# A change to a kernel

A Trainium2 kernel in raw Bass. Each change is traced through the code before it is run; then its result is given, and at the end why.

## The inputs

The reference program's inputs, by name, type and shape:

~~~text
x: float32 [1, 512, 512]
ctx_1024: float32 [1, 8192, 512]
itok_BxS_0_4095: int32 [1, 512]
itok_BxS2_1_4095: int32 [1, 8192]
L0_xattn_W_q: float32 [512, 512]
L0_xattn_b_q: float32 [512]
L0_xattn_W_kv: float32 [512, 1024]
L0_xattn_b_kv: float32 [1024]
L0_xattn_W_o: float32 [512, 512]
L0_xattn_b_o: float32 [512]
L0_attn_w_qkv: float32 [512, 1536]
L0_attn_w_o: float32 [512, 512]
L0_attn_log_scale: float32 [16]
L0_ffn_router_w: float32 [32, 512]
L0_ffn_router_bias: float32 [32]
L0_ffn_gate_w: float32 [32, 128, 512]
L0_ffn_up_w: float32 [32, 128, 512]
L0_ffn_down_w: float32 [32, 512, 128]
L0_ffn_sgate_w: float32 [512, 512]
L0_ffn_sup_w: float32 [512, 512]
L0_ffn_sdown_w: float32 [512, 512]
~~~

## The kernel

This version passes the check below. Parts that the changes do not touch are left out, as marked.

~~~python
import math
from contextlib import ExitStack
import concourse.bass as bass
from concourse import mybir
F32 = mybir.dt.float32
F32R = mybir.dt.float32r
I32 = mybir.dt.int32
ALU = mybir.AluOpType
ACT = mybir.ActivationFunctionType
AX = mybir.AxisListType.X
T = 512
D = 512
NKEY = 8192
NCH = 16
NE = 36
SCALE = 1.0 / math.sqrt(32.0)
EPS = 1e-5
MAGIC = 12582912.0
INV2PI = 0.15915494309189535
P2A = 6.28125
P2B = 0.0019350051879882812
P2C = 3.019915981956753e-07
HALF_PI = 1.5707963267948966
NEG = -1.0e30
class Engine:
    def __init__(self, e, sem):
        self.e, self.sem, self.n, self.seen = e, sem, 0, {}
    def wait(self, *marks):
        for m in marks:
            if m is None:
                continue
            if isinstance(m, list):
                self.wait(*m)
                continue
            sem, value = m
            if self.seen.get(id(sem), 0) < value:
                self.e.wait_ge(sem, value)
                self.seen[id(sem)] = value
    def sig(self, ins):
        self.n += 1
        ins.then_inc(self.sem, 1)
        return (self.sem, self.n)
    def last(self):
        return (self.sem, self.n) if self.n else None
class Lane:
    def __init__(self, sem):
        self.sem, self.n = sem, 0
    def dma(self, q, out, in_):
        out, in_ = (a.bitcast(F32) if a.dtype == F32R else a for a in (out, in_))
        q.e.dma_start(out, in_).then_inc(self.sem, 16)
        self.n += 16
        return (self.sem, self.n)
def build(nc, A, out):
    top = ExitStack()
    with top:
        def sem(name):
            return top.enter_context(nc.semaphore(name))
        PE = Engine(nc.tensor, sem("pe_done"))
        DV = Engine(nc.vector, sem("dve_done"))
        AC = Engine(nc.scalar, sem("act_done"))
        PL = Engine(nc.gpsimd, sem("pool_done"))
        SP = Engine(nc.sync, sem("sp_done"))
        lanes = []
        def lane(name):
            lanes.append(Lane(sem(name)))
            return lanes[-1]
        def stack():
            st = ExitStack()
            def sb(name, shape, dt=F32):
                return st.enter_context(nc.sbuf_tensor(name, shape, dt))
            return st, sb
        def barrier():
            marks = [x.last() for x in (PE, DV, AC, PL)] + [(l.sem, l.n) for l in lanes if l.n]
            for x in (PE, DV, AC, PL, SP):
                x.wait(marks)
        def split(src, hi, lo, ready, free=None, lo_engine=None):
            AC.wait(ready, free)
            m = AC.sig(nc.scalar.copy(hi, src))
            x = lo_engine or DV
            x.wait(ready, free, m)
            return x.sig(x.e.tensor_tensor(lo, src, hi.bitcast(F32), ALU.subtract))
        def mm3(o, lh, ll, rh, rl, nk, first=True, last=True, between=None):
            for k in range(nk):
                nc.tensor.matmul(o, lh(k), rh(k), start=first and k == 0, stop=False)
                nc.tensor.matmul(o, lh(k), rl(k), start=False, stop=False)
                ins = nc.tensor.matmul(o, ll(k), rh(k), start=False, stop=last and k == nk - 1)
                if between and k < nk - 1:
                    between()
            return ins
# ... lines 90 to 96 stand in the diff
        ident = sbp("ident", [128, 128])
        cst = sbp("cst", [128, 48])
        ones = sbp("ones", [128, 32])
        X = sbp("X", [128, 4, 512])
        st6 = sbp("st6", [128, 4, 6])
# ... lines 102 to 107 stand in the diff
        l_w = lane("l_w")
        t_const = l_c.dma(SP, ident[:, :], A["c_ident"])
# ... lines 110 to 115 stand in the diff
            for t in range(4):
                m = DV.sig(nc.vector.bn_stats(st6[:, t, :], src[:, t, :]))
            DV.wait(m)
            for t in range(4):
                m = DV.sig(nc.vector.bn_aggr(mv[:, t, :], st6[:, t, :]))
            AC.wait(m, t_eps)
            m = AC.sig(nc.scalar.activation(rstd[:, :], mv[:, :, 1], ACT.Sqrt, bias=epst[:, 0:1]))
            DV.wait(m)
            m = DV.sig(nc.vector.reciprocal(rstd[:, :], rstd[:, :]))
            DV.wait(m, free)
            norm = []
            for t in range(4):
                norm.append(DV.sig(nc.vector.tensor_scalar(xn[:, t, :], src[:, t, :], mv[:, t, 0:1], rstd[:, t:t + 1],
                                                           ALU.subtract, ALU.mult)))
            return transpose_split(lambda t, c: xn[:, t, c * 128:(c + 1) * 128], hT, lT, norm, free)
        def transpose_split(blk, hT, lT, ready, free=None):
            PE.wait(ready, t_const, free)
            tr = []
            for c in range(4):
                for t in range(4):
                    ins = nc.tensor.transpose(PS[:, c, t * 128:(t + 1) * 128], blk(t, c), ident[:, :])
                tr.append(PE.sig(ins))
            done = []
            for c in range(4):
# ... lines 140 to 155 stand in the diff
                m_ = ln.dma(q, dst[32 * i:32 * i + 32, :, :],
                            qscr[w_].rearrange("(p h) g n -> p (h g n)", h=4))
            return m_
        p0, sb0 = stack()
        wq = sb0("wq", [128, 4, 512])
        wqh = sb0("wqh", [128, 4, 512], F32R)
        wql = sb0("wql", [128, 4, 512], F32R)
        wkv = sb0("wkv", [128, 4, 1024])
# ... lines 164 to 171 left out
        t_wq = l_w.dma(SP, wq[:, :, :], A["wq"].rearrange("(k p) n -> p k n", p=128))
        tp = None
        for b in range(8):
            tp = l_b.dma(AC, posi[16 * b:16 * b + 16, 0:1024],
                         A["pos_k"][0:1, b * 1024:(b + 1) * 1024].to_broadcast([16, 1024]))
        tp = l_b.dma(AC, posi[:, 1024:1536], A["pos_q"].to_broadcast([128, 512]))
        t_wq = l_w.dma(SP, wkv[:, :, :], A["wkv"].rearrange("(k p) n -> p k n", p=128))
        def sincos(a, n_, r, cosv, sinv, ready):
            done = []
            for shift, dst in ((0.0, sinv), (0.25, cosv)):
                DV.wait(ready, done)
                m = DV.sig(nc.vector.tensor_scalar(n_, a, INV2PI, shift, ALU.mult, ALU.add))
                DV.wait(m)
                m = DV.sig(nc.vector.tensor_scalar(n_, n_, MAGIC, MAGIC, ALU.add, ALU.subtract))
                DV.wait(m)
                m = DV.sig(nc.vector.scalar_tensor_tensor(r, n_, -P2A, a, ALU.mult, ALU.add))
                for part in (P2B, P2C):
                    DV.wait(m)
                    m = DV.sig(nc.vector.scalar_tensor_tensor(r, n_, -part, r, ALU.mult, ALU.add))
                if shift:
                    DV.wait(m)
                    m = DV.sig(nc.vector.tensor_scalar(r, r, HALF_PI, None, ALU.add))
                DV.wait(m)
                m = DV.sig(nc.vector.tensor_scalar(r, r, 3.1415925, -3.1415925, ALU.min, ALU.max))
                AC.wait(m)
                done.append(AC.sig(nc.scalar.activation(dst, r, ACT.Sin)))
            return done
# ... lines 199 to 217 left out
        for g in range(4):
            ins = mm3(PS[:, 4 + g, :], lambda k: wqh[:, k, g * 128:(g + 1) * 128], lambda k: wql[:, k, g * 128:(g + 1) * 128],
                      lambda k: xh[:, k, :], lambda k: xl[:, k, :], 4)
            m = PE.sig(ins)
            AC.wait(m)
            if g == 0:
                AC.wait(t_wqs)
            ev.append(AC.sig(nc.scalar.activation(wq[:, g, :], PS[:, 4 + g, :], ACT.Identity, bias=cst[:, 8 + g:9 + g])))
        def swap(q, ln, dst, src):
            ln.dma(q, dst[0:64, :, :], src[64:128, :, :])
            return ln.dma(q, dst[64:128, :, :], src[0:64, :, :])
# ... lines 229 to 239 left out
        for hd in range(4):
# ... lines 241 to 243 left out
        l_q = lane("l_q")
        t_qscr = write_parts(SP, l_q, (qh, ql))
        barrier()
# ... lines 247 to 267 left out
        def load_y(c):
            if c < NCH:
                SP.wait(yhm.get(c - 1), ylm.get(c - 1))
                yin[c] = l_y.dma(SP, y[0][:, :, :], A["y"][c].rearrange("p (k n) -> p k n", k=4))
        def load_cs(c):
            if c < NCH:
                SP.wait(rope_done.get(c - 2))
# ... lines 275 to 277 left out
        def split_y(c):
            if c >= NCH:
                return
            AC.wait(yin[c], k_use.get(c - 2))
            yhm[c] = AC.sig(nc.scalar.copy(yh[c % 2][:, :, :], y[0][:, :, :]))
            PL.wait(yin[c], k_use.get(c - 2), yhm[c])
            ylm[c] = PL.sig(nc.gpsimd.tensor_tensor(yl[c % 2][:, :, :], y[0][:, :, :], yh[c % 2][:, :, :].bitcast(F32),
                                                    ALU.subtract))
        def max_pair(c, i):
# ... lines 287 to 291 left out
            for t in range(2):
                qt = 2 * qp + t
                ins = nc.tensor.matmul(PS[:, 2 * b + t, :], Qbd[:, h, qt * 128:(qt + 1) * 128], kh[c % 2][:, g, :],
# ... lines 295 to 305 left out
        for c in range(NCH + 1):
            todo = [(c - 1, i) for i in range(32)] if c >= 1 else []
            kev, ropes = [], []
            if c < NCH:
# ... lines 310 to 312 left out
                for u in range(8):
# ... lines 314 to 316 left out
                    H, L = yh[c % 2], yl[c % 2]
# ... lines 318 to 320 left out
                    if u < 4:
                        ins = mm3(PS[:, 6 + b, :], lambda k: Wh[:, k, u * 128:(u + 1) * 128],
                                  lambda k: Wl[:, k, u * 128:(u + 1) * 128], lambda k: H[:, k, :], lambda k: L[:, k, :], 4,
                                  between=between)
                    else:
                        j = u - 4
                        ins = mm3(PS[:, 6 + b, :], lambda k: H[:, k, j * 128:(j + 1) * 128],
# ... lines 328 to 331 left out
                    AC.wait(m)
                    if u < 4:
                        AC.wait(rope_done.get(c - 1))
                        m = AC.sig(nc.scalar.activation(kr[:, u, :], PS[:, 6 + b, :], ACT.Identity,
                                                        bias=cst[:, 12 + u:13 + u]))
                        kev.append(m)
                    else:
                        AC.wait(v_out.get(c - 1))
# ... lines 340 to 342 left out
                    if u == 3:
                        SP.wait(kev)
                        t_sw = swap(SP, l_sw, ks, kr)
                        PL.wait(kev, csm[c])
                        cosb = cs[c % 2][:, 0, :]
                        sinb = cs[c % 2][:, 1, :]
                        PL.wait(t_sw)
                        for g in range(4):
                            a = PL.sig(nc.gpsimd.tensor_tensor(kr[:, g, :], kr[:, g, :], cosb, ALU.mult))
                            b_ = PL.sig(nc.gpsimd.tensor_tensor(ks[:, g, :], ks[:, g, :], sinb, ALU.mult))
                            PL.wait(a, b_)
                            ropes.append(PL.sig(nc.gpsimd.tensor_tensor(kr[:, g, :], kr[:, g, :], ks[:, g, :], ALU.add)))
                    between()
                SP.wait(vlast)
                v_out[c] = l_vo.dma(SP, vscr[c], vo[0][:, :, :])
                AC.wait(max_last.get(c - 2), kh_out.get(c - 2))
                for g in range(4):
                    AC.wait(ropes[g])
                    khm[c, g] = AC.sig(nc.scalar.copy(kh[c % 2][:, g, :], kr[:, g, :]))
                PL.wait(khm[c, 3], kl_out.get(c - 1))
                rope_done[c] = PL.sig(nc.gpsimd.tensor_tensor(kl[:, :, :], kr[:, :, :], kh[c % 2][:, :, :].bitcast(F32),
                                                              ALU.subtract))
                SP.wait(khm[c, 3])
                kh_out[c] = l_ko.dma(SP, kscr[:, c, 0].rearrange("g p n -> p g n"), kh[c % 2][:, :, :])
                SP.wait(rope_done[c])
                kl_out[c] = l_ko.dma(SP, kscr[:, c, 1].rearrange("g p n -> p g n"), kl[:, :, :])
                kh_out[c] = kl_out[c]
            else:
                for x in todo:
                    max_pair(*x)
# ... lines 373 to 390 stand in the diff
        m = DV.sig(nc.vector.tensor_reduce(nm[:, :, :], mpart[:, :, :, :], AX, ALU.max, negate=True))
        PE.wait(m)
        for qt in range(4):
            ins = nc.tensor.transpose(PS[0:16, 0, qt * 128:(qt + 1) * 128], nm[:, :, qt], ident[:, :])
# ... lines 395 to 402 stand in the diff
        kin, vin, qk_use, pv_use = {}, {}, {}, {}
        def load_k(n):
            if n >= NB:
                return
            g, c = n // NCH, n % NCH
            i = n % 3
            SP.wait(pv_use.get(n - 3), qk_use.get(n - 3))
            kin[n] = l_k[i].dma(SP, kp[i][0:64, :, :], kscr[g, c, 0].rearrange("(r p h) n -> r p (h n)", r=1, h=4)
# ... lines 411 to 432 stand in the diff
                if j == 2:
                    load_k(n + 2)
                PE.wait(kin[n])
                for pr in range(2):
                    b = npair % 3
                    npair += 1
                    PE.wait(spfree[b])
                    for i in range(2):
                        hd = 2 * pr + i
                        ins = nc.tensor.matmul(PS[:, 2 * b + i, :], kp[n % 3][0:97, hd, j * 128:(j + 1) * 128],
                                               Qs[0:97, 4 * hd + g, :], start=True, stop=True)
                    m = PE.sig(ins)
                    if j == 3:
                        qk_use[n] = m
                    AC.wait(m, Pfree.get(s - 4), accm.get(s - 4))
# ... lines 448 to 464 stand in the diff
                if kt == 0:
                    PE.wait(ofree)
# ... lines 467 to 644 stand in the diff
                    t_at.append(DV.sig(nc.vector.tensor_tensor(
# ... lines 646 to 666 stand in the diff
        rwl = sbm("rwl", [128, 4, 32], F32R)
        rb = sbm("rb", [128, 32])
        lg = sbm("lg", [128, 4, 32])
        sc = sbm("sc", [128, 4, 32])
        m8 = sbm("m8", [128, 4, 8])
        col = sbm("col", [128, 4, 4])
        rp = sbm("rp", [128, 4, 32])
        wT = sbm("wT", [NE, 512])
        t_rw = l_w.dma(SP, rw[:, :, :], A["router_w"].rearrange("(k p) n -> p k n", p=128))
        t_rw = l_w.dma(SP, rb[:, :], A["router_b"].to_broadcast([128, 32]))
        t_xT = layernorm_T(X, xn3, xh3, xl3, t_x)
        t_wT0 = PL.sig(nc.gpsimd.memset(wT[:, :], 1.0))
        PE.wait(split(rw[:, :, :], rwh[:, :, :], rwl[:, :, :], t_rw), t_xT)
        for t in range(4):
            ins = mm3(PS[:, 4, t * 32:(t + 1) * 32], lambda k: xh3[:, k, t * 128:(t + 1) * 128],
                      lambda k: xl3[:, k, t * 128:(t + 1) * 128], lambda k: rwh[:, k, :], lambda k: rwl[:, k, :], 4)
        m = PE.sig(ins)
        DV.wait(m)
        for t in range(4):
            m = DV.sig(nc.vector.tensor_tensor(lg[:, t, :], PS[:, 4, t * 32:(t + 1) * 32], rb[:, :], ALU.add))
        DV.wait(m)
        m = DV.sig(nc.vector.tensor_reduce(col[:, :, 0], lg[:, :, :], AX, ALU.max, negate=True))
        AC.wait(m)
        for t in range(4):
            m = AC.sig(nc.scalar.activation(sc[:, t, :], lg[:, t, :], ACT.Exp, bias=col[:, t, 0:1],
                                            accum_out=col[:, t, 1:2]))
        DV.wait(m)
        m = DV.sig(nc.vector.reciprocal(col[:, :, 2], col[:, :, 1]))
        DV.wait(m)
        for t in range(4):
            m = DV.sig(nc.vector.tensor_scalar(sc[:, t, :], sc[:, t, :], col[:, t, 2:3], None, ALU.mult))
# ... lines 698 to 701 left out
        m = DV.sig(nc.vector.tensor_reduce(col[:, :, 3], m8[:, :, 0:4], AX, ALU.add))
# ... lines 703 to 705 left out
        m = DV.sig(nc.vector.reciprocal(col[:, :, 1], col[:, :, 3]))
# ... lines 707 to 713 left out
        m = DV.sig(nc.vector.tensor_tensor(rp[:, :, :], rp[:, :, :], sc[:, :, :], ALU.mult))
        DV.wait(m)
        for t in range(4):
            m = DV.sig(nc.vector.tensor_scalar(rp[:, t, :], rp[:, t, :], col[:, t, 1:2], None, ALU.mult))
        PE.wait(m)
        for t in range(4):
            ins = nc.tensor.transpose(PS[0:32, 5, t * 128:(t + 1) * 128], rp[:, t, :], ident[:, :])
        m = PE.sig(ins)
        AC.wait(m, t_wT0)
        m = AC.sig(nc.scalar.copy(wT[0:32, :], PS[0:32, 5, :]))
# ... lines 724 to 730 stand in the diff
        sg = [sbm(f"sg{i}", [128, 512]) for i in range(2)]
# ... lines 732 to 744 stand in the diff
                es[e] = split(W[e % 3][:, :], Eh[e % 3][:, :], El[e % 3][:, :], win[e], dn.get(e - 3), PL)
        for e in range(3):
            load_e(e)
        split_e(0)
        for e in range(NE + 1):
            if e < NE:
                split_e(e + 1)
                H, L = Eh[e % 3], El[e % 3]
                PE.wait(es[e])
                marks = []
                for i in range(2):
                    PE.wait(um.get(e - 2))
                    ins = mm3(PS[:, 4 + 2 * (e % 2) + i, :],
                              lambda k: H[:, i * 512 + k * 128:i * 512 + (k + 1) * 128],
                              lambda k: L[:, i * 512 + k * 128:i * 512 + (k + 1) * 128],
                              lambda k: xh3[:, k, :], lambda k: xl3[:, k, :], 4)
                    marks.append(PE.sig(ins))
                G, U = PS[:, 4 + 2 * (e % 2), :], PS[:, 5 + 2 * (e % 2), :]
                AC.wait(marks[0], hm.get(e - 2))
                sgm[e] = AC.sig(nc.scalar.activation(sg[e % 2][:, :], G, ACT.Silu))
                DV.wait(sgm[e], marks[1], hm.get(e - 2))
                um[e] = m = DV.sig(nc.vector.tensor_tensor(hf_[e % 2][:, :], sg[e % 2][:, :], U, ALU.mult))
                DV.wait(m, win[e])
                m = DV.sig(nc.vector.tensor_tensor(hf_[e % 2][:, :], hf_[e % 2][:, :], wb[e % 3][:, :], ALU.mult))
                hm[e] = split(hf_[e % 2][:, :], hh[e % 2][:, :], hl_[e % 2][:, :], m, dn.get(e - 2))
                load_e(e + 3)
            if e >= 1:
                z = e - 1
                PE.wait(hm[z])
                H, L = Eh[z % 3][:, 1024:1536], El[z % 3][:, 1024:1536]
                for t in range(4):
                    ins = mm3(PS[:, t, :], lambda k: hh[z % 2][:, t * 128:(t + 1) * 128],
                              lambda k: hl_[z % 2][:, t * 128:(t + 1) * 128], lambda k: H, lambda k: L, 1,
                              first=z == 0, last=z == NE - 1)
                dn[z] = PE.sig(ins)
        DV.wait(dn[NE - 1])
        for t in range(4):
            m = DV.sig(nc.vector.tensor_tensor(X[:, t, :], X[:, t, :], PS[:, t, :], ALU.add))
        SP.wait(m)
# ... lines 784 to 790 stand in the diff
    import numpy as np
    import concourse.bacc as _bacc
    from concourse import mybir as _mybir
    from concourse.bass_utils import run_bass_kernel_spmd as _run
    I = {k: np.asarray(v) for k, v in inputs.items()}
    f = np.float32
    ar = {}
# ... lines 798 to 801 left out
    ar["wo_x"] = I["L0_xattn_W_o"]
    ar["b_o"] = I["L0_xattn_b_o"].reshape(1, 512)
# ... lines 804 to 809 left out
    ar["w_qkv"] = np.ascontiguousarray(I["L0_attn_w_qkv"][:, cols])
    ar["w_o"] = I["L0_attn_w_o"]
# ... lines 812 to 817 left out
    cst = np.zeros((128, 48), f)
# ... lines 819 to 838 left out
    w_e = np.empty((NE, 128, 1536), f)
# ... lines 840 to 844 left out
    feed, A = {}, {}
    for name, a in ar.items():
        a = np.ascontiguousarray(a)
        feed["in_" + name] = a
        A[name] = nc.dram_tensor("in_" + name, a.shape, _mybir.dt.from_np(a.dtype), kind="ExternalInput").ap()
# ... lines 850 to 853 left out
~~~

## The check

Each version is built for the chip and then run in the instruction-level simulator with its race detector on. The run must end, and the outputs must be finite and agree with the reference within bounds. A version can fail by a data race, a semaphore race, a deadlock, NaN or inf, wrong values, a read of memory that it has not written, or a refusal by the build. The simulator fills memory that was never written with NaN and refuses most reads of bytes that still belong to an earlier tile.

## Change 1, to the kernel above

~~~diff
--- before.py
+++ after.py
@@ -90,7 +90,7 @@
         kscr = nc.dram_tensor("kscr", (4, NCH, 2, 128, 512), F32, kind="Internal").ap()
         vscr = nc.dram_tensor("vscr", (NCH, 128, 4, 512), F32, kind="Internal").ap()
         cscr = nc.dram_tensor("cscr", (8, 2, 2, 16, 2, 512), F32, kind="Internal").ap()
-        qscr = nc.dram_tensor("qscr", (2, 128, 4, 512), F32, kind="Internal").ap()
+        qscr = nc.dram_tensor("qscr", (4, 128, 4, 512), F32, kind="Internal").ap()
         wscr = nc.dram_tensor("wscr", (NE, 512), F32, kind="Internal").ap()
         PS = top.enter_context(nc.psum_tensor("PS", [128, 8, 512], F32))
         base, sbp = stack()
@@ -102,6 +102,7 @@
         mv = sbp("mv", [128, 4, 2])
         rstd = sbp("rstd", [128, 4])
         epst = sbp("epst", [128, 1])
+        hpi = sbp("hpi", [128, 1])
         l_c = lane("l_const")
         l_a = lane("l_a")
         l_b = lane("l_b")
@@ -110,6 +111,7 @@
         t_const = l_c.dma(SP, cst[:, :], A["cst"])
         t_x = l_a.dma(SP, X[:, :, :], A["x"].rearrange("o (t p) d -> p (o t) d", p=128))
         t_ones = DV.sig(nc.vector.memset(ones[:, :], 1.0))
+        DV.sig(nc.vector.memset(hpi[:, :], HALF_PI))
         t_eps = DV.sig(nc.vector.memset(epst[:, :], EPS))
         def layernorm_T(src, xn, hT, lT, ready, free=None):
             DV.wait(ready)
@@ -140,16 +142,16 @@
                 done.append(split(PS[:, c, :], hT[:, c, :], lT[:, c, :], tr[c], free))
             return done
         cross, sbc = stack()
-        qh = sbc("qh", [128, 4, 512], F32R)
-        ql = sbc("ql", [128, 4, 512], F32R)
         mpart = sbc("mpart", [128, 16, 4, NCH])
         s1, sb1 = stack()
+        qh = sb1("qh", [128, 4, 512], F32R)
+        ql = sb1("ql", [128, 4, 512], F32R)
         Wh = sb1("Wh", [128, 4, 1024], F32R)
         Wl = sb1("Wl", [128, 4, 1024], F32R)
         Qbd = sb1("Qbd", [128, 16, 512], F32R)
-        def write_parts(q, ln, parts):
+        def write_parts(q, ln, parts, first=0):
             for i, p_ in enumerate(parts):
-                m_ = ln.dma(q, qscr[i], p_[:, :, :])
+                m_ = ln.dma(q, qscr[first + i], p_[:, :, :])
             return m_
         def stack_rows(q, ln, dst, which):
             for i, w_ in enumerate(which):
@@ -373,18 +375,22 @@
         barrier()
         s1b.close()
         s1.close()
+        R = [sbc(f"R{i}", [128, 4, 512], F32R) for i in range(4)]
+        cs2 = sbc("cs2", [128, 2, 4, 512])
         s2, sb2 = stack()
-        OTh = sbc("OTh", [128, 4, 512], F32R)
-        OTl = sbc("OTl", [128, 4, 512], F32R)
         Qs = sb2("Qs", [128, 16, 512], F32R)
         nm = sb2("nm", [128, 16, 4])
         nmT = sb2("nmT", [16, 512], F32R)
         kp = [sb2(f"kp{i}", [128, 4, 512], F32R) for i in range(3)]
         vt = [sb2(f"vt{i}", [128, 4, 128]) for i in range(3)]
         P = [sb2(f"P{i}", [128, 4, 512]) for i in range(4)]
-        acc = [sb2(f"acc{i}", [128, 4, 512]) for i in range(2)]
+        acc = [[sb2(f"acc{g}{i}", [128, 4, 512]) for i in range(2)] for g in range(2)]
         rec = sb2("rec", [128, 512])
-        on = sb2("on", [128, 512])
+        on = [sb2(f"on{i}", [128, 512]) for i in range(2)]
+        pr2 = sb2("pr2", [128, 512])
+        tm2 = sb2("tm2", [128, 512])
+        n2 = sb2("n2", [128, 512])
+        ex = sb2("ex", [128, 4])
         l_k = [lane(f"l_k{i}") for i in range(3)]
         l_v = [lane(f"l_v{i}") for i in range(3)]
         t_qst = stack_rows(SP, l_q, Qs, (0, 1, 0))
@@ -395,8 +401,6 @@
         m = PE.sig(ins)
         AC.wait(m)
         t_nmT = AC.sig(nc.scalar.copy(nmT[:, :], PS[0:16, 0, :]))
-        SP.wait(t_nmT)
-        t_qst = l_q.dma(SP, Qs[96:97, :, :], nmT[:, :])
         for i in range(3):
             t_k1 = PL.sig(nc.gpsimd.memset(kp[i][96:97, :, :].bitcast(F32), 1.0))
         NB = 4 * NCH
@@ -411,22 +415,62 @@
                                 .to_broadcast([2, 32, 2048]))
             kin[n] = l_k[i].dma(SP, kp[i][64:96, :, :], kscr[g, c, 1].rearrange("(p h) n -> p (h n)", h=4))
             vin[n] = l_v[i].dma(SP, vt[i][:, :, :], vscr[c][:, :, g * 128:(g + 1) * 128])
-        for n in range(2):
-            load_k(n)
+        load_k(0)
+        SP.wait(t_nmT)
+        t_qst = l_q.dma(SP, Qs[96:97, :, :], nmT[:, :])
+        load_k(1)
+        t_pos = l_a.dma(SP, n2[:, :], A["c_pos"].to_broadcast([128, 512]))
+        t_wo = l_w.dma(SP, acc[1][0][:, :, :], A["wo_x"].rearrange("(k p) n -> p k n", p=128))
+        t_ex = AC.sig(nc.scalar.activation(ex[:, :], cst[:, 4:8], ACT.Exp))
+        PL.wait(t_pos, t_ex, t_k1)
+        def pool(ins):
+            m_ = PL.sig(ins)
+            PL.wait(m_)
+            return m_
+        pool(nc.gpsimd.tensor_scalar(pr2[:, :], n2[:, :], cst[:, 2:3], None, ALU.mult))
+        for g in range(4):
+            a = cs2[:, 1, g, :]
+            pool(nc.gpsimd.tensor_scalar(a, pr2[:, :], ex[:, g:g + 1], None, ALU.mult))
+            pool(nc.gpsimd.tensor_scalar(n2[:, :], a, INV2PI, MAGIC, ALU.mult, ALU.add))
+            pool(nc.gpsimd.tensor_scalar(n2[:, :], n2[:, :], MAGIC, None, ALU.subtract))
+            for part in (P2A, P2B, P2C):
+                pool(nc.gpsimd.tensor_scalar(tm2[:, :], n2[:, :], part, None, ALU.mult))
+                pool(nc.gpsimd.tensor_tensor(a, a, tm2[:, :], ALU.subtract))
+            t_ang2 = pool(nc.gpsimd.tensor_scalar(a, a, 3.1415925, -3.1415925, ALU.min, ALU.max))
         spfree = [t_nmT, None, None]
         npair = 0
-        Pfree = {}
-        expm = {}
-        accm = {}
+        Pfree, expm, accm = {}, {}, {}
         O, DEN = PS[:, 6, :], PS[:, 7, :]
-        ofree = None
+        ofree = dfree = None
         LAG = 2
         total = NB * 4
         PE.wait(t_qst, t_k1, t_ones)
-        accw = [None, None]
+        accfree = [None, None]
+        final = {}
         def on_pe(kt):
             return kt % 8 == 7
-        for s in range(total + LAG):
+        def denominators(g):
+            PE.wait(accm[64 * g + 62], accm[64 * g + 61])
+            for i in range(2):
+                for hd in range(4):
+                    ins = nc.tensor.matmul(PS[32 * hd:32 * hd + 32, 7, :], ones[:, :], acc[g % 2][i][:, hd, :],
+                                           start=False, stop=i == 1)
+            accfree[g % 2] = final[g] = PE.sig(ins)
+        def outputs(g):
+            DV.wait(final[g])
+            m_ = DV.sig(nc.vector.reciprocal(rec[:, :], DEN))
+            DV.wait(m_, onm[g])
+            free = m_
+            o = on[g % 2]
+            m_ = DV.sig(nc.vector.tensor_tensor(o[:, :], o[:, :], rec[:, :], ALU.mult))
+            DV.wait(m_)
+            m_ = DV.sig(nc.vector.tensor_scalar(o[:, :], o[:, :], cst[:, 16 + g:17 + g], None, ALU.add))
+            DV.wait(m_)
+            m_ = DV.sig(nc.vector.tensor_copy(R[0][:, g, :], o[:, :]))
+            DV.wait(m_)
+            return free, DV.sig(nc.vector.tensor_tensor(R[1][:, g, :], o[:, :], R[0][:, g, :].bitcast(F32), ALU.subtract))
+        onm, out_done = {}, {}
+        for s in range(total + LAG + 4):
             if s < total:
                 n, j = s // 4, s % 4
                 g, kt = s // 64, s % 64
@@ -448,17 +492,20 @@
                     expm[s, pr] = spfree[b] = AC.sig(nc.scalar.activation(
                         P[s % 4][:, 2 * pr:2 * pr + 2, :], PS[:, 2 * b:2 * b + 2, :], ACT.Exp, scale=SCALE))
                 if not on_pe(kt):
-                    a = acc[g % 2]
+                    nth = kt - kt // 8
+                    a = acc[g % 2][nth % 2]
+                    before = [q for q in range(s - 1, s - 5, -1) if q >= 0 and not on_pe(q)][1] if nth >= 2 else None
                     DV.wait(expm[s, 0], expm[s, 1])
-                    if kt == 0:
-                        DV.wait(accw[g % 2])
+                    if nth < 2:
+                        DV.wait(accfree[g % 2], t_wos if g == 1 else None)
                         accm[s] = DV.sig(nc.vector.tensor_copy(a[:, :, :], P[s % 4][:, :, :]))
                     else:
-                        DV.wait(DV.last())
+                        DV.wait(accm[before])
                         accm[s] = DV.sig(nc.vector.tensor_tensor(a[:, :, :], a[:, :, :], P[s % 4][:, :, :], ALU.add))
-                    acclast = accm[s]
-            if s >= LAG:
-                z = s - LAG
+                if s == 8:
+                    t_wos = split(acc[1][0][:, :, :], R[2][:, :, :], R[3][:, :, :], t_wo, None, PL)
+            z = s - LAG
+            if 0 <= z < total:
                 n, j = z // 4, z % 4
                 g, kt = z // 64, z % 64
                 PE.wait(vin[n], expm[z, 0], expm[z, 1])
@@ -467,178 +514,179 @@
                 for hd in range(4):
                     ins = nc.tensor.matmul(PS[32 * hd:32 * hd + 32, 6, :], vt[n % 3][:, j, 32 * hd:32 * hd + 32],
                                            P[z % 4][:, hd, :], start=kt == 0, stop=kt == 63)
+                if kt == 63:
+                    m = PE.sig(ins)
+                    AC.wait(m)
+                    onm[g] = ofree = AC.sig(nc.scalar.copy(on[g % 2][:, :], O))
                 if on_pe(kt):
+                    if kt == 7:
+                        PE.wait(dfree)
                     for hd in range(4):
                         ins = nc.tensor.matmul(PS[32 * hd:32 * hd + 32, 7, :], ones[:, :], P[z % 4][:, hd, :],
                                                start=kt == 7, stop=False)
-                Pfree[z] = pv_use[n] = PE.sig(ins)
-                if kt == 63:
-                    PE.wait(accm[64 * g + 62])
-                    for hd in range(4):
-                        ins = nc.tensor.matmul(PS[32 * hd:32 * hd + 32, 7, :], ones[:, :], acc[g % 2][:, hd, :],
-                                               start=False, stop=True)
-                    accw[g % 2] = m = PE.sig(ins)
-                    DV.wait(m)
-                    m = DV.sig(nc.vector.reciprocal(rec[:, :], DEN))
-                    DV.wait(m)
-                    ofree = m = DV.sig(nc.vector.tensor_tensor(on[:, :], O, rec[:, :], ALU.mult))
-                    DV.wait(m)
-                    m = DV.sig(nc.vector.tensor_scalar(on[:, :], on[:, :], cst[:, 16 + g:17 + g], None, ALU.add))
-                    DV.wait(m)
-                    m = DV.sig(nc.vector.tensor_copy(OTh[:, g, :], on[:, :]))
-                    DV.wait(m)
-                    t_ot = DV.sig(nc.vector.tensor_tensor(OTl[:, g, :], on[:, :], OTh[:, g, :].bitcast(F32), ALU.subtract))
+                Pfree[z] = pv_use[n] = PE.sig(ins) if kt != 63 or on_pe(63) else m
+            if z >= 64 and z % 64 == 1:
+                denominators(z // 64 - 1)
+            if z >= 64 and z % 64 == 2:
+                dfree, t_ot = outputs(z // 64 - 1)
         barrier()
         s2.close()
-        p3, sb3 = stack()
-        def project(wname, OH, OL, extra, tagn):
-            st, sbq = stack()
-            w = sbq(f"w{tagn}", [128, 4, 512])
-            wh = sbq(f"wh{tagn}", [128, 4, 512], F32R)
-            wl = sbq(f"wl{tagn}", [128, 4, 512], F32R)
-            t = l_w.dma(SP, w[:, :, :], A[wname].rearrange("(k p) n -> p k n", p=128))
-            tb = None
-            if extra is not None:
-                bo = sbq(f"bo{tagn}", [128, 512])
-                tb = l_c.dma(SP, bo[:, :], A[extra].to_broadcast([128, 512]))
-            PE.wait(split(w[:, :, :], wh[:, :, :], wl[:, :, :], t))
+        me, sbe = stack()
+        W = [sbe(f"We{i}", [128, 1536]) for i in range(3)]
+        V2 = sbe("V2", [128, 4, 512])
+        l_e = [lane(f"l_e{i}") for i in range(3)]
+        def project(extra):
+            done = []
             for qt in range(4):
-                ins = mm3(PS[:, qt, :], lambda k: OH[:, k, qt * 128:(qt + 1) * 128], lambda k: OL[:, k, qt * 128:(qt + 1) * 128],
-                          lambda k: wh[:, k, :], lambda k: wl[:, k, :], 4)
-                m_ = PE.sig(ins)
-                DV.wait(m_)
+                PE_m = PE.sig(mm3(PS[:, qt, :], lambda k: R[0][:, k, qt * 128:(qt + 1) * 128],
+                                  lambda k: R[1][:, k, qt * 128:(qt + 1) * 128],
+                                  lambda k: R[2][:, k, :], lambda k: R[3][:, k, :], 4))
+                DV.wait(PE_m)
                 m_ = DV.sig(nc.vector.tensor_tensor(X[:, qt, :], X[:, qt, :], PS[:, qt, :], ALU.add))
                 if extra is not None:
-                    DV.wait(m_, tb)
-                    m_ = DV.sig(nc.vector.tensor_tensor(X[:, qt, :], X[:, qt, :], bo[:, :], ALU.add))
-            return st, m_
-        st, t_x = project("wo_x", OTh, OTl, "b_o", "x")
-        barrier()
-        st.close()
-        cross.close()
-        sa, sbs = stack()
-        cs2 = sbs("cs2", [128, 2, 4, 512])
-        sx, sby = stack()
-        ang2 = sby("ang2", [128, 4, 512])
-        n2 = sby("n2", [128, 4, 512])
-        r2 = sby("r2", [128, 4, 512])
-        ex = sby("ex", [128, 4])
-        m = AC.sig(nc.scalar.activation(ex[:, :], cst[:, 4:8], ACT.Exp))
-        t_i = l_a.dma(SP, n2[:, 0, :], A["c_pos"].to_broadcast([128, 512]))
-        DV.wait(t_i)
-        a = DV.sig(nc.vector.tensor_scalar(r2[:, 0, :], n2[:, 0, :], cst[:, 2:3], None, ALU.mult))
-        DV.wait(a, m)
-        for g in range(4):
-            m = DV.sig(nc.vector.tensor_scalar(ang2[:, g, :], r2[:, 0, :], ex[:, g:g + 1], None, ALU.mult))
-        t2 = sincos(ang2[:, :, :], n2[:, :, :], r2[:, :, :], cs2[:, 0, :, :], cs2[:, 1, :, :], m)
-        DV.wait(t2)
-        t_cs2 = DV.sig(nc.vector.tensor_scalar(cs2[:, 1, :, :], cs2[:, 1, :, :], cst[:, 1:2], None, ALU.mult))
-        barrier()
-        sx.close()
-        sy, sbz = stack()
-        QK = [sbz(f"QK{i}", [128, 16, 512], F32R) for i in range(2)]
-        V2 = sbz("V2", [128, 4, 512])
-        mask = sbz("mask", [128, 128])
+                    DV.wait(m_)
+                    m_ = DV.sig(nc.vector.tensor_tensor(X[:, qt, :], X[:, qt, :], extra, ALU.add))
+                done.append(m_)
+            return done, PE_m
         sz, sbw = stack()
+        bo = sbw("bo", [128, 512])
         xn2 = sbw("xn2", [128, 4, 512])
-        xh2 = sbw("xh2", [128, 4, 512], F32R)
-        xl2 = sbw("xl2", [128, 4, 512], F32R)
-        w3 = sbw("w3", [128, 4, 512])
-        w3h = sbw("w3h", [128, 4, 512], F32R)
-        w3l = sbw("w3l", [128, 4, 512], F32R)
-        qk = sbw("qk", [128, 4, 512])
+        qk = [sbw(f"qk{i}", [128, 4, 512]) for i in range(2)]
+        w3 = [sbw(f"w3{i}", [128, 4, 512]) for i in range(3)]
+        w3h = [sbw(f"w3h{i}", [128, 4, 512], F32R) for i in range(2)] + [R[2]]
+        w3l = [sbw(f"w3l{i}", [128, 4, 512], F32R) for i in range(2)] + [R[3]]
         qkh = sbw("qkh", [128, 4, 512], F32R)
         qkl = sbw("qkl", [128, 4, 512], F32R)
-        t_mask = l_c.dma(SP, mask[:, :], A["c_mask"])
-        t_xT = layernorm_T(X, xn2, xh2, xl2, t_x)
-        use = None
+        t = l_c.dma(SP, bo[:, :], A["b_o"].to_broadcast([128, 512]))
+        DV.wait(t)
+        l_w3 = [lane(f"l_w3{i}") for i in range(3)]
+        t_w3 = [l_w3[p_].dma(SP, w3[p_][:, :, :], A["w_qkv"].rearrange("(k p) n -> p k n", p=128)[:, :, p_ * 512:(p_ + 1) * 512])
+                for p_ in range(3)]
+        for e in range(3):
+            l_e[e].dma(SP, W[e][:, :], A["w_e"][e])
+        t_x, t_used = project(bo[:, :])
+        AC.wait(t_ang2)
+        m = AC.sig(nc.scalar.activation(cs2[:, 0, :, :], cs2[:, 1, :, :], ACT.Abs))
+        AC.wait(m, t_eps)
+        AC.sig(nc.scalar.activation(cs2[:, 1, :, :], cs2[:, 1, :, :], ACT.Sin))
+        t_sin = AC.sig(nc.scalar.activation(cs2[:, 0, :, :], cs2[:, 0, :, :], ACT.Sin, scale=-1.0, bias=hpi[:, 0:1]))
+        PL.wait(t_sin)
+        t_cs2 = PL.sig(nc.gpsimd.tensor_scalar(cs2[:, 1, :, :], cs2[:, 1, :, :], cst[:, 1:2], None, ALU.mult))
+        t_ws = [split(w3[p_][:, :, :], w3h[p_][:, :, :], w3l[p_][:, :, :], t_w3[p_], t_used if p_ == 2 else None, PL)
+                for p_ in range(3)]
+        t_xT = layernorm_T(X, xn2, R[0], R[1], t_x)
         qks = None
+        rot = None
         for part in range(3):
-            SP.wait(use)
-            t = l_w.dma(SP, w3[:, :, :], A["w_qkv"].rearrange("(k p) n -> p k n", p=128)[:, :, part * 512:(part + 1) * 512])
-            t = split(w3[:, :, :], w3h[:, :, :], w3l[:, :, :], t, use)
-            PE.wait(t, t_xT)
+            PE.wait(t_ws[part], t_xT)
             evs = []
             for u in range(4):
-                PE.wait(use)
                 o = PS[:, 4 + u, :]
+                if part:
+                    PE.wait(prev[u])
                 if part < 2:
-                    ins = mm3(o, lambda k: w3h[:, k, u * 128:(u + 1) * 128], lambda k: w3l[:, k, u * 128:(u + 1) * 128],
-                              lambda k: xh2[:, k, :], lambda k: xl2[:, k, :], 4)
+                    ins = mm3(o, lambda k: w3h[part][:, k, u * 128:(u + 1) * 128],
+                              lambda k: w3l[part][:, k, u * 128:(u + 1) * 128],
+                              lambda k: R[0][:, k, :], lambda k: R[1][:, k, :], 4)
                 else:
-                    ins = mm3(o, lambda k: xh2[:, k, u * 128:(u + 1) * 128], lambda k: xl2[:, k, u * 128:(u + 1) * 128],
-                              lambda k: w3h[:, k, :], lambda k: w3l[:, k, :], 4)
-                m = PE.sig(ins)
-                AC.wait(m, qks)
-                evs.append(AC.sig(nc.scalar.copy((qk if part < 2 else V2)[:, u, :], o)))
-            use = [m] + evs
+                    ins = mm3(o, lambda k: R[0][:, k, u * 128:(u + 1) * 128], lambda k: R[1][:, k, u * 128:(u + 1) * 128],
+                              lambda k: w3h[2][:, k, :], lambda k: w3l[2][:, k, :], 4)
+                AC.wait(PE.sig(ins))
+                if part == 0:
+                    ins = nc.scalar.mul(qk[0][:, u, :], o, SCALE)
+                else:
+                    ins = nc.scalar.copy((qk[1] if part == 1 else V2)[:, u, :], o)
+                evs.append(AC.sig(ins))
+            prev = evs
             if part < 2:
-                SP.wait(evs, qks)
-                t = swap(SP, l_b, xn2, qk)
-                DV.wait(t, evs, t_cs2)
-                a = DV.sig(nc.vector.tensor_tensor(qk[:, :, :], qk[:, :, :], cs2[:, 0, :, :], ALU.mult))
+                SP.wait(evs, rot)
+                x = qk[part]
+                t = swap(SP, l_b, xn2, x)
+                PL.wait(evs, t_cs2, t)
+                a = PL.sig(nc.gpsimd.tensor_tensor(x[:, :, :], x[:, :, :], cs2[:, 0, :, :], ALU.mult))
+                DV.wait(t, t_cs2)
                 b = DV.sig(nc.vector.tensor_tensor(xn2[:, :, :], xn2[:, :, :], cs2[:, 1, :, :], ALU.mult))
                 DV.wait(a, b)
-                m = DV.sig(nc.vector.tensor_tensor(qk[:, :, :], qk[:, :, :], xn2[:, :, :], ALU.add))
-                m = split(qk[:, :, :], qkh[:, :, :], qkl[:, :, :], m, qks)
+                rot = DV.sig(nc.vector.tensor_tensor(x[:, :, :], x[:, :, :], xn2[:, :, :], ALU.add))
+                m = split(x[:, :, :], qkh[:, :, :], qkl[:, :, :], rot, qks)
                 SP.wait(m)
-                SP.wait(write_parts(SP, l_q, (qkh, qkl)))
-                t_st = stack_rows(SP, l_q, QK[part], (0, 1, 0) if part == 0 else (0, 0, 1))
-                qks = [m, t_st]
+                qks = write_parts(SP, l_q, (qkh, qkl), 2 * part)
         barrier()
         sz.close()
         s4, sb4 = stack()
-        Pm = [sb4(f"Pm{i}", [128, 512]) for i in range(3)]
-        PT = [sb4(f"PT{i}", [128, 4, 128]) for i in range(3)]
+        QK = [sb4(f"QK{i}", [128, 16, 512], F32R) for i in range(2)]
+        idr = sb4("idr", [128, 128], F32R)
+        mkr = sb4("mkr", [128, 128], F32R)
+        mask = sb4("mask", [128, 128])
+        Pm = [sb4(f"Pm{i}", [128, 2, 512]) for i in range(2)]
+        PT = [sb4(f"PT{i}", [128, 4, 128]) for i in range(4)]
         mx = sb4("mx", [128, 64])
-        nb = sb4("nb", [128, 64])
         sm = sb4("sm", [128, 4, 16])
         ri = sb4("ri", [128, 4, 16])
         at = sb4("at", [128, 4, 512])
-        units = [(qt, h) for qt in range(4) for h in range(16)]
+        wo2 = sb4("wo2", [128, 4, 512])
+        l_m = lane("l_m")
+        t_mask = l_m.dma(SP, mask[:, :], A["c_mask"])
+        stack_rows(SP, l_q, QK[0], (0, 1, 0))
+        t_st = stack_rows(SP, l_q, QK[1], (2, 2, 3))
+        t_wo = l_w.dma(SP, wo2[:, :, :], A["w_o"].rearrange("(k p) n -> p k n", p=128))
+        AC.sig(nc.scalar.copy(idr[:, :], ident[:, :]))
+        AC.wait(t_mask)
+        t_mkr = AC.sig(nc.scalar.copy(mkr[:, :], mask[:, :]))
+        t_wos = split(wo2[:, :, :], R[2][:, :, :], R[3][:, :, :], t_wo, None, PL)
+        PE.wait(t_st, t_mkr)
+        units = [(qt, hp) for qt in range(4) for hp in range(8)]
         mk = {}
         t_at = []
-        for s in range(len(units) + 2):
-            if s < len(units):
-                qt, h = units[s]
+        nu = len(units)
+        for s in range(nu + 2):
+            if s < nu:
+                qt, hp = units[s]
                 w = 128 * (qt + 1)
-                S_ = PS[:, s % 3, 0:w]
-                PE.wait(mk.get(("e", s - 3)))
-                m = PE.sig(nc.tensor.matmul(S_, QK[0][0:96, 4 * (h % 4) + h // 4, qt * 128:(qt + 1) * 128], QK[1][0:96, 4 * (h % 4) + h // 4, 0:w],
-                                            start=True, stop=True))
-                DV.wait(m, t_mask)
-                dg = PS[:, s % 3, w - 128:w]
-                m = DV.sig(nc.vector.tensor_tensor(dg, dg, mask[:, :], ALU.add))
-                DV.wait(m)
-                m = DV.sig(nc.vector.tensor_reduce(mx[:, s:s + 1], S_, AX, ALU.max))
-                DV.wait(m)
-                m = DV.sig(nc.vector.tensor_scalar(nb[:, s:s + 1], mx[:, s:s + 1], -SCALE, None, ALU.mult))
-                AC.wait(m, mk.get(("t", s - 3)))
-                mk["e", s] = AC.sig(nc.scalar.activation(Pm[s % 3][:, 0:w], S_, ACT.Exp, bias=nb[:, s:s + 1], scale=SCALE,
-                                                         accum_out=sm[:, qt, h:h + 1]))
-            if 1 <= s < len(units) + 1:
+                b = 2 * (s % 2)
+                PE.wait(mk.get(("e", s - 2)))
+                for i in range(2):
+                    h = 2 * hp + i
+                    hx = 4 * (h % 4) + h // 4
+                    nc.tensor.matmul(PS[:, b + i, 0:w], QK[0][0:96, hx, qt * 128:(qt + 1) * 128], QK[1][0:96, hx, 0:w],
+                                     start=True, stop=False)
+                    ins = nc.tensor.matmul(PS[:, b + i, w - 128:w], idr[:, :], mkr[:, :], start=False, stop=True)
+                DV.wait(PE.sig(ins))
+                m = DV.sig(nc.vector.tensor_reduce(mx[:, 2 * s:2 * s + 2], PS[:, b:b + 2, 0:w], AX, ALU.max, negate=True))
+                AC.wait(m, mk.get(("t", s - 2)))
+                for i in range(2):
+                    h = 2 * hp + i
+                    mk["e", s] = AC.sig(nc.scalar.activation(Pm[s % 2][:, i, 0:w], PS[:, b + i, 0:w], ACT.Exp,
+                                                             bias=mx[:, 2 * s + i:2 * s + i + 1],
+                                                             accum_out=sm[:, qt, h:h + 1]))
+            if 1 <= s < nu + 1:
                 z = s - 1
-                qt, h = units[z]
-                PE.wait(mk["e", z], mk.get(("c", z - 3)))
-                for j in range(qt + 1):
-                    ins = nc.tensor.transpose(PS[:, 3 + z % 3, j * 128:(j + 1) * 128], Pm[z % 3][:, j * 128:(j + 1) * 128],
-                                              ident[:, :])
-                mk["t", z] = PE.sig(ins)
-                x, cp = (AC, nc.scalar.copy) if z % 2 else (DV, nc.vector.tensor_copy)
-                x.wait(mk["t", z], mk.get(("v", z - 3)))
-                mk["c", z] = x.sig(cp(PT[z % 3][:, 0:qt + 1, :],
-                                      PS[:, 3 + z % 3, 0:128 * (qt + 1)].rearrange("p (j n) -> p j n", n=128)))
+                qt, hp = units[z]
+                PE.wait(mk["e", z])
+                for i in range(2):
+                    PE.wait(mk.get(("c", z - 1, i)))
+                    for j in range(qt + 1):
+                        ins = nc.tensor.transpose(PS[:, 4 + i, j * 128:(j + 1) * 128],
+                                                  Pm[z % 2][:, i, j * 128:(j + 1) * 128], ident[:, :])
+                    mk["t", z] = PE.sig(ins)
+                    x, cp = (AC, nc.scalar.copy) if i else (DV, nc.vector.tensor_copy)
+                    x.wait(mk["t", z], mk.get(("v", z - 2)))
+                    mk["c", z, i] = x.sig(cp(PT[2 * (z % 2) + i][:, 0:qt + 1, :],
+                                             PS[:, 4 + i, 0:128 * (qt + 1)].rearrange("p (j n) -> p j n", n=128)))
             if s >= 2:
                 z = s - 2
-                qt, h = units[z]
-                o = PS[:, 6 + qt % 2, h * 32:(h + 1) * 32]
-                PE.wait(mk["c", z])
-                if h == 0 and qt >= 2:
-                    PE.wait(t_at[qt - 2])
-                for j in range(qt + 1):
-                    ins = nc.tensor.matmul(o, PT[z % 3][:, j, :], V2[:, j, h * 32:(h + 1) * 32], start=j == 0, stop=j == qt)
+                qt, hp = units[z]
+                for i in range(2):
+                    h = 2 * hp + i
+                    o = PS[:, 6 + qt % 2, h * 32:(h + 1) * 32]
+                    PE.wait(mk["c", z, i])
+                    if h == 0 and qt >= 2:
+                        PE.wait(t_at[qt - 2])
+                    for j in range(qt + 1):
+                        ins = nc.tensor.matmul(o, PT[2 * (z % 2) + i][:, j, :], V2[:, j, h * 32:(h + 1) * 32],
+                                               start=j == 0, stop=j == qt)
                 mk["v", z] = m = PE.sig(ins)
-                if h == 15:
+                if hp == 7:
                     DV.wait(m, mk["e", z])
                     m = DV.sig(nc.vector.reciprocal(ri[:, qt, :], sm[:, qt, :]))
                     DV.wait(m)
@@ -646,21 +694,13 @@
                         at[:, qt, :].rearrange("p (h d) -> p h d", d=32),
                         PS[:, 6 + qt % 2, :].rearrange("p (h d) -> p h d", d=32),
                         ri[:, qt, :].rearrange("p (h o) -> p h o", o=1).to_broadcast([128, 16, 32]), ALU.mult)))
+        t = transpose_split(lambda t_, c: at[:, t_, c * 128:(c + 1) * 128], R[0], R[1], t_at, mk["e", nu - 1])
+        PE.wait(t, t_wos)
+        t_x, _ = project(None)
         barrier()
-        OT2h = sb4("OT2h", [128, 4, 512], F32R)
-        OT2l = sb4("OT2l", [128, 4, 512], F32R)
-        t = transpose_split(lambda t_, c: at[:, t_, c * 128:(c + 1) * 128], OT2h, OT2l, t_at)
-        PE.wait(t)
-        st, t_x = project("w_o", OT2h, OT2l, None, "s")
-        barrier()
-        st.close()
         s4.close()
-        sy.close()
-        sa.close()
-        p3.close()
-        me, sbm = stack()
-        xh3 = sbm("xh3", [128, 4, 512], F32R)
-        xl3 = sbm("xl3", [128, 4, 512], F32R)
+        mo, sbm = stack()
+        xh3, xl3 = R[0], R[1]
         xn3 = sbm("xn3", [128, 4, 512])
         rw = sbm("rw", [128, 4, 32])
         rwh = sbm("rwh", [128, 4, 32], F32R)
@@ -724,7 +764,6 @@
         SP.wait(m)
         t_ws = l_c.dma(SP, wscr, wT[:, :])
         barrier()
-        W = [sbm(f"We{i}", [128, 1536]) for i in range(3)]
         Eh = [sbm(f"Eh{i}", [128, 1536], F32R) for i in range(3)]
         El = [sbm(f"El{i}", [128, 1536], F32R) for i in range(3)]
         wb = [sbm(f"wb{i}", [128, 512]) for i in range(3)]
@@ -732,13 +771,13 @@
         hf_ = [sbm(f"hf{i}", [128, 512]) for i in range(2)]
         hh = [sbm(f"hh{i}", [128, 512], F32R) for i in range(2)]
         hl_ = [sbm(f"hl{i}", [128, 512], F32R) for i in range(2)]
-        l_e = [lane(f"l_e{i}") for i in range(3)]
         win, es, gu, dn, hm, sgm, um = {}, {}, {}, {}, {}, {}, {}
         def load_e(e):
             if e >= NE:
                 return
             SP.wait(es.get(e - 3), hm.get(e - 3))
-            l_e[e % 3].dma(SP, W[e % 3][:, :], A["w_e"][e])
+            if e >= 3:
+                l_e[e % 3].dma(SP, W[e % 3][:, :], A["w_e"][e])
             win[e] = l_e[e % 3].dma(SP, wb[e % 3][:, :], wscr[e:e + 1, :].to_broadcast([128, 512]))
         def split_e(e):
             if e < NE:
@@ -784,7 +823,9 @@
         l_out = lane("l_out")
         t_out = l_out.dma(SP, out.rearrange("o (t p) d -> p (o t) d", p=128), X[:, :, :])
         SP.wait([(l.sem, l.n) for l in lanes if l.n])
+        mo.close()
         me.close()
+        cross.close()
         base.close()
 INV_FREQ = None
 def kernel(**inputs):
~~~

### Trace

1. Hunks in order.
   - `qscr` grows to 4 slots. `hpi` and its memset are added. `qh`/`ql` move into `s1`, and `write_parts` gains `first`.
   - Cross attention: `R[0..3]` and `cs2` go into `cross`. There are four `acc` and two `on` tiles. Angles are computed on Pool, and `load_k(0)` moves ahead of the `nmT` DMA.
   - `denominators` and `outputs` are deferred (banks 6, 7), and `wo_x` is staged in `acc[1][0]`.
   - `W` and `V2` are allocated early, with the first three expert loads. There are three `w3` slots on their own lanes, and q is pre-scaled.
   - Self attention works on head pairs: scores in banks 0-3, transposes in 4-5, outputs in 6-7, and the mask goes in by matmul.
   - The MoE takes `xh3, xl3 = R[0], R[1]`, and `load_e` skips the W DMA for e<3.

2. Space.
   - Base is 512+192+128+8192+96+32+16+4+4 = 9176 B. `mpart` 4096, `R` 32768 and `cs2` 16384 bring it to 62424.
   - `s2` holds Qs 32768, nm 256, nmT 2048, kp 24576, vt 6144, P 32768, acc 32768, rec 2048, on 4096, pr2/tm2/n2 6144 and ex 16: 143632.
   - The total is 206056 of about 212992, so 6936 B remain.
   - With `W` and `V2` the floor is 89048. `sz` adds 100352 and `s4` adds 100608, both near 190 KB. These fit.

3. Lifetimes. `qh`/`ql` die at `s1.close()`. Do later parts need them? Stage 2 takes q from `qscr` through `stack_rows`. The close order `mo`, `me`, `cross`, `base` reverses the opening.

4. Lane `l_q` in `s2`: three row DMAs, then the `nmT` DMA. PE waits only for the last `t_qst`, which is the full sum, so no partial count is used. `SP.wait(t_nmT)` depends on AC, PE and DV work that needs nothing from SP. `load_k(0)` touches partitions 0:96, while the memset touches 96.

5. Pool angles. `PL.wait(t_pos, t_ex, t_k1)` covers `n2` and `ex`. Each `pool()` waits for its own mark, so consecutive Pool steps are ordered. `n2` is overwritten only after `pr2` is complete. The reduction is n = round(a/2π), then three subtractions and a clamp to ±3.1415925. Operands are in SBUF, legal for Pool.

6. Accumulators.
   - s=0: nth 0, copy into acc[0][0]. s=1: copy into [1]. s=2: candidates q = 1,0, so `[1]` is 0, which is the same tile.
   - s=8: nth 8-1=7, tile 1. q = 7,6,5,4 with 7 dropped gives [6,5,4], so `[1]` is 5. Its nth is 5, tile 1: correct.
   - s=64 (g=1): q is not consulted for nth<2. s=66: q = 65,64,63,62 with 63 dropped, so `[1]` is 64, tile 0: correct.
   - kt 61 has nth 54 and kt 62 has nth 55. `denominators` waits for exactly both.

7. Is `acc[1][0]` still being read as `wo_x` when g=1 starts? `DV.wait(accfree[g % 2], t_wos if g == 1 else None)` closes it. `t_wos` is the Pool mark, and Pool waited for the AC copy. For g=2 and 3 `accfree` is `final[g-2]`.

8. Bank 7.
   - Group 0: kt=7 starts it and the later on-PE tiles add. At z=65 `denominators(0)` adds with `start=False`. At z=66 `outputs(0)` reads it and returns the reciprocal's mark.
   - At z=71 `PE.wait(dfree)` precedes the next start. Could PE write bank 7 between z=66 and z=71? Only kt%8==7 writes it, so no.
   - Last group: z=257 and 258. The loop runs to s=261, z=259, so both are reached.

9. Bank 6. At kt=63 a PE mark releases the AC copy, and the next group's kt=0 waits for `ofree`. The second mark, after the denominator matmuls, becomes `Pfree`, so P is not overwritten early. Does reuse of `on[g%2]` by AC need a DV wait? AC has by then waited for `accm` marks that come after `outputs(g-2)` on DV's count, and DV is strict FIFO. No cycle: `outputs(g)` waits for PE at s=67, which needs only `accm` marks queued earlier.

10. Projection. The barrier covers `R`, `t_wos` and `t_ot`. X gets bank qt, then `bo` after `DV.wait(t)`. The split for p_=2 overwrites `R[2]`/`R[3]` with `t_used`, the last projection matmul, as `free`. `layernorm_T` overwrites `R[0]`/`R[1]` with no `free`. Is that a race? Its AC copies wait for transposes that come after the projection matmuls, and the Trainium skill's TensorE page says MATMULs complete in program order. `t_x` also carries every PE mark. It holds.

11. Trig. Abs writes half 0. `AC.wait(m, t_eps)` then precedes the in-place Sin on half 1. `hpi` is memset before `epst` on DV, so `t_eps` covers it. sin(π/2−|a|) is cos a, with its argument within ±π/2. `t_sin` gates Pool's sign multiply, and `t_cs2` gates both users.

12. QKV.
   - Each part has its own weight slot and lane. `if part: PE.wait(prev[u])` protects bank 4+u.
   - Swap: SP waits for `evs`, which lie after the layernorm transposes reading `xn2`, and in part 1 for `rot`. Pool multiplies x in place only after `t`, the full lane count. DV adds after `a` and `b`.
   - `qkh` reuse is held by `qks`, the sum over both writes. Slots are 0,1 then 2,3, read back as (0,1,0) and (2,2,3), giving hi·hi + lo·hi + hi·lo.

13. Self-attention scores.
   - s=0 uses banks 0,1 and s=1 banks 2,3. s=2 waits for `e` of 0, whose last mark covers both exps and, through `m`, the DV reduce.
   - `mx` columns 2s, 2s+1 reach 63. The reduce over [128,2,w] gives [128,2], negated. q already carries SCALE, so the bias needs none.
   - The mask matmul adds only to the last 128 columns, with `start=False` right after a `start=True` over 0:w, so the bits are set there. Its `stop` covers fewer columns, and the Trainium skill's PSUM page says the last flag has no observable effect. `c_mask`'s contents are left out; nothing printed shows them non-finite. `idr` and `mkr` are written before `t_mkr`.

14. Transposes and outputs. At s=1, z=0 banks 4 and 5 fill. At z=1 each waits for `("c", 0, i)`. `PT` slots are 0,1 and 2,3, and the copy waits for `v` of z-2, issued one trip earlier. `Pm[s%2]` waits for `t` of s-2. Every awaited mark is queued before its waiter: s=2 PE needs e0, then e1 with c0, then c0. s=33 does only PV of unit 31. Bank 6+qt%2 is released by `t_at[qt-2]` at h=0.

15. Tail. `transpose_split` writes banks 0-3 after `e` of 31 and all `t_at`. Projection waits for `t` and `t_wos`. `R[2]`/`R[3]` were rewritten after a barrier. The W preloads for e<3 are covered by barriers before the MoE splits. `win` then counts `wb`, and for e≥3 it counts both DMAs.

16. Weighing: no fault was found. The riskiest new access is `acc[1][0]` doubling as weight staging, closed by the `t_wos` wait. Next comes deferred bank 7, closed by `PE.wait(dfree)`. Remaining doubt rests on the partial `stop` range in the simulator and on Abs or the Pool forms in the builder. The forecast is a pass.

Verdict before the run: it passes the check (chance of passing: 80 in 100).

### Result

The version passed the check.

## Why change 1 passed

A near version failed with a data race:

~~~text
RaceCondition: Serialization hazard (Pool instruction with Q7 core 0 writing SBUF partitions 96-111 then Pool instruction with Q7 core 6 writing SBUF partitions 96-111): the earlier instruction is Pool instruction #232 and engine Pool is only synchronized with Pool instructions through #229 when the current instruction issues; two Q7 cores both reading, or both writing, the same 16 SBUF partitions at the same time can corrupt data and hang the Pool engine (seen on trn2 hardware). Make the Pool engine wait for the earlier instruction's completion before it issues the current one.
Earlier instruction:
[cut]
~~~

From that version to this one:

~~~diff
--- before.py
+++ after.py
@@ -423,5 +423,5 @@
         t_wo = l_w.dma(SP, acc[1][0][:, :, :], A["wo_x"].rearrange("(k p) n -> p k n", p=128))
         t_ex = AC.sig(nc.scalar.activation(ex[:, :], cst[:, 4:8], ACT.Exp))
-        PL.wait(t_pos, t_ex)
+        PL.wait(t_pos, t_ex, t_k1)
         def pool(ins):
             m_ = PL.sig(ins)
@@ -603,5 +603,5 @@
                 x = qk[part]
                 t = swap(SP, l_b, xn2, x)
-                PL.wait(evs, t_cs2)
+                PL.wait(evs, t_cs2, t)
                 a = PL.sig(nc.gpsimd.tensor_tensor(x[:, :, :], x[:, :, :], cs2[:, 0, :, :], ALU.mult))
                 DV.wait(t, t_cs2)
~~~

The easiest place to break is the start of the angle work on Pool. Three memsets write `kp[i][96:97, :, :]`, and then `pr2[:, :]` is written over 128 partitions. The bytes differ and no data passes between them, so only the cores matter. Counted from each operand's start partition, the memset puts core 0 on partitions 96-111, while the full-width `tensor_scalar` puts core 6 there.

The message states the deciding rule: two Q7 cores both reading or both writing the same 16 partitions need a completion wait between them. The Trainium skill's GPSIMD page adds that consecutive Pool instructions are no barrier between cores.

`PL.wait(t_pos, t_ex, t_k1)` closes it, because `t_k1` is the last memset's mark. The near version lacked `t_k1`. Its message has Pool synchronized through #229 and names #232 as the earlier instruction, likely the third memset, with the first `tensor_scalar` likely the later one. `pool()` then waits after every angle instruction.

The near version also lacked `t` in `PL.wait(evs, t_cs2, t)`. Without it, Pool overwrites `x` while `swap` may still be reading it by DMA. That race comes from the code; the printed message does not name it, and no run of that edit alone is shown. The passing version closes it too.

On a chip. No chip run of this version is shown, and a pass in the simulator leaves that open.

The trace in hindsight. The forecast was right. Step 12 closed the `swap` race with `t`. The memset hazard was not argued: step 4 noted partition 96, but step 5 said the wait "covers `n2` and `ex`" and gave no reason for `t_k1`.

Two steps hold false words. Step 8, "Only kt%8==7 writes it": `denominators` writes bank 7 too, at z=65, 129, 193 and 257, all outside the interval from z=66 to 71 and its repeats. Step 9, "needs only `accm` marks": PE's queue at s=67 also waits on loads and exps, and `outputs` waits for `onm[g]`.

The space sums recount correctly. Step 13 left `c_mask`'s contents open. The result settles, for this check, the doubts about the `stop` range, Abs and the Pool forms.

To carry over. When full-width Pool work is placed after a Pool instruction that starts at another partition, map each to its Q7 cores from its own start partition and find a completion wait between them, even if they share no bytes. When an in-place multiply moves to Pool, check that it waits for any DMA still reading that tile.
